# A change to a kernel

A Trainium2 kernel in Tile for eight cores. Each change is traced through the code before it is run; then its result is given, and at the end why.

## The inputs

From the reference program:

~~~python
kernel_name = 'mk_prb_d1_jaxref_r8_80b134'
~~~

The reference program's inputs, by name, type and shape, before any split over the cores:

~~~text
L0_attn_x: bfloat16 [4, 1024, 128]
L0_attn_wq: bfloat16 [128, 128]
L0_attn_bq: bfloat16 [128]
L0_attn_wk: bfloat16 [128, 128]
L0_attn_bk: bfloat16 [128]
L0_attn_wv: bfloat16 [128, 128]
L0_attn_bv: bfloat16 [128]
L0_attn_wo: bfloat16 [128, 128]
L0_attn_bo: bfloat16 [128]
L0_ffn_norm_scale: bfloat16 [128]
L0_ffn_gate_w: bfloat16 [32, 128]
L0_ffn_gate_b: bfloat16 [32]
L0_ffn_w1: bfloat16 [32, 256, 128]
L0_ffn_b1: bfloat16 [32, 256]
L0_ffn_w2: bfloat16 [32, 128, 128]
L0_ffn_b2: bfloat16 [32, 128]
~~~

## The kernel

This version passes the check below. Lines that stand in the diff are not repeated here, as marked.

~~~python
import ml_dtypes
import numpy as np
from concourse import bass, mybir
F32 = mybir.dt.float32
BF = mybir.dt.bfloat16
FH = mybir.dt.float16
ALU = mybir.AluOpType
ACT = mybir.ActivationFunctionType
AXX = mybir.AxisListType.X
NEG = -1e30
ALPHA = 1.702
SCMAX = float(7 * ALPHA / (1 + np.exp(-7 * ALPHA)))
# ... lines 13 to 19 stand in the diff
        "L0_ffn_w1": (R8, None, None),
        "L0_ffn_w2": (R8, None, None),
        "L0_ffn_b1": (R8, None),
    }
def kernel(tc, ins, outs):
    nc = tc.nc
    V, S, G, T = nc.vector, nc.scalar, nc.gpsimd, nc.tensor
    g = lambda n: ins["L0_" + n]
    bf = ml_dtypes.bfloat16
    cst = np.zeros((128, 516), np.float32)
    cst[:, :128] = np.eye(128)
    jj, pp = np.arange(130)[None, :], np.arange(128)[:, None]
    cst[:, 128:258] = np.where(jj >= pp + 2, 0, NEG)
    cst[:, 258:388] = np.where(jj <= pp, 0, NEG)
    cst[0, 388:] = -1 / 128
    cst[1, 388:] = -7 / 128
    c_id = nc.inline_tensor(cst.astype(bf), "c_id")
    rk = np.zeros((2, 3, 1024), np.float32)
    for h in range(2):
        rk[h, 0, :512] = 1
        rk[h, 1, 511] = 1
        rk[h, 0, 512:] = NEG * h
        rk[h, 1, 512] = NEG * (1 - h)
        rk[h, 2, 512:] = 1
# ... lines 44 to 157 stand in the diff
        for u in range(2):
# ... lines 159 to 286 stand in the diff
                T.matmul(sT[:, i], lhsT=xnT[:, m * 128:(m + 1) * 128], rhs=(qT if m < 4 else qTo)[:], start=True, stop=False)
                if m < 4:
                    for n in range(4):
# ... lines 290 to 354 stand in the diff
            cc.wait_inc(recv, 16, acquire=[every[:]])
        nc.sync.dma_start(out=outs[0].rearrange("b s d -> (b s d)").rearrange("(r p f) -> p r f", r=8, p=128), in_=every[:])
~~~

## The check

Each version is built for the chip and then run in the instruction-level simulator with its race detector on. The run must end, and the outputs must be finite and agree with the reference within bounds. A version can fail by a data race, a semaphore race, a deadlock, NaN or inf, wrong values, a read of memory that it has not written, or a refusal by the build. The simulator fills memory that was never written with NaN and refuses most reads of bytes that still belong to an earlier tile. Tile gives a tile its slot at its first write; tiles of one tag take their slots in the order in which the code first writes them, while other ready work may be reordered; a deadlock over slots is found when the kernel is built.

## Change 1, to the kernel above

~~~diff
--- before.py
+++ after.py
@@ -13,7 +13,6 @@
 EPS = 1e-5
 R8 = ("core_a", "core_b", "hbm")
 LAG = 2
-AHEAD = 6
 def input_shard_spec():
     return {
         "L0_attn_x": (("core_a", "core_b"), None, None),
@@ -44,114 +43,101 @@
     rk = rk[:, [2, 0, 1]]
     c_rk = nc.inline_tensor(rk.reshape(6, 1024).astype(bf), "c_rk")
     c_hf = nc.inline_tensor(np.repeat(np.array([1, 0], np.float32), 128)[:, None], "c_hf")
-    with tc.sbuf_pool(name="sb", bufs=1) as sb, tc.psum_pool(name="pw", bufs=3) as pw, tc.psum_pool(name="pm", bufs=1) as pm, tc.psum_pool(name="pa", bufs=1) as pa, tc.sbuf_pool(name="wk", bufs=4) as wk, tc.tile_pool(name="dr", bufs=1, space=bass.MemoryType.DRAM) as dr:
-        bcast = lambda ap, n: bass.AP(tensor=ap.tensor, offset=ap.offset, ap=[[0, 128], [1, n]])
-        wup = sb.tile([128, 512], BF, name="wup")
+    E = mybir.EngineType
+    with tc.sbuf_pool(name="sb", bufs=1) as sb, tc.psum_pool(name="pw", bufs=3) as pw, tc.psum_pool(name="pm", bufs=1) as pm, tc.psum_pool(name="pa", bufs=1) as pa, tc.sbuf_pool(name="wk", bufs=4) as wk, tc.tile_pool(name="dr", bufs=1, space=bass.MemoryType.DRAM) as dr, tc.manual_schedule(engines={E.PE, E.Activation, E.DVE}):
+        t_ = lambda shape, dt, name: sb.tile(shape, dt, name=name)
+        wup = t_([128, 512], BF, "wup")
         V.memset(wup[:], 0.0)
         wps = pw.tile([128, 512], F32, name="wps", tag="w")
         for i in range(9):
             T.matmul(wps[:], lhsT=wup[:, 0:128], rhs=wup[:], start=True, stop=True)
-        hh = nc.sync.partition_id() & 1
-        x = g("attn_x")[0]
-        xk = sb.tile([128, 8, 128], BF, name="xk")
-        cid = sb.tile([128, 516], BF, name="cid")
-        wat = sb.tile([128, 4, 128], BF, name="wat")
-        rkt = sb.tile([128, 1024], BF, name="rkt")
+        rkt = t_([128, 1024], BF, "rkt")
         V.memset(rkt[:], 0.0)
-        onr = sb.tile([128, 128], BF, name="onr")
+        onr = t_([128, 128], BF, "onr")
         V.memset(onr[:], 0.0)
         V.memset(onr[0:1, :], 1.0)
-        hf = sb.tile([128, 1], F32, name="hf")
-        w1n = sb.tile([128, 4, 2, 128], BF, name="w1n")
-        w2n = sb.tile([128, 4, 128], BF, name="w2n")
-        ncol = sb.tile([128, 1], BF, name="ncol")
-        bcc = sb.tile([2, 1024], BF, name="bcc")
-        gwn = sb.tile([32, 128], BF, name="gwn")
-        nsb = sb.tile([32, 128], BF, name="nsb")
-        bcol = sb.tile([128, 2], BF, name="bcol")
-        gbb = sb.tile([128, 32], BF, name="gbb")
-        bor = sb.tile([1, 128], BF, name="bor")
-        b2n = sb.tile([32, 128], BF, name="b2n")
-        wa = lambda i, n: (wat[:, i], g("attn_" + n)[:, :])
+        bcc = t_([2, 1024], BF, "bcc")
         bci = bcc[:].rearrange("p (f t) -> p f t", t=2)
         V.memset(bci[:, :, 0], 0.0)
         V.memset(bci[:, :, 1], 1.0)
+        ones1 = t_([1, 128], BF, "ones1")
+        V.memset(ones1[:], 1.0)
+        vt = t_([128, 8, 129], BF, "vt")
+        V.memset(vt[:, :, 128:129], 1.0)
+        hh = nc.sync.partition_id() & 1
+        x = g("attn_x")[0]
+        xk = t_([128, 8, 128], BF, "xk")
+        cid = t_([128, 516], BF, "cid")
+        wat = t_([128, 4, 128], BF, "wat")
+        hf = t_([128, 1], F32, "hf")
+        w1n = t_([128, 4, 2, 128], BF, "w1n")
+        w2n = t_([128, 4, 128], BF, "w2n")
+        ncol = t_([128, 1], BF, "ncol")
+        gwn = t_([32, 128], BF, "gwn")
+        nsb = t_([32, 128], BF, "nsb")
+        bcol = t_([128, 2], BF, "bcol")
+        gbb = t_([128, 32], BF, "gbb")
+        bor = t_([1, 128], BF, "bor")
+        b2n = t_([32, 128], BF, "b2n")
+        wa = lambda i, n: (wat[:, i], g("attn_" + n)[:, :])
         for o, i in [(cid[:], c_id[:, :]),
                      (w1n[:], g("ffn_w1").rearrange("e (p t) h -> p e t h", t=2)),
+                     (w2n[:], g("ffn_w2").rearrange("e h f -> h e f")),
                      (bcc[0:1, :], g("ffn_b1").rearrange("e f -> (e f)").unsqueeze(0))]:
             nc.scalar.dma_start(out=o, in_=i)
-        for o, i in [(bcol[:, 0:1], g("attn_bq")[:].unsqueeze(1)),
+        for o, i in [(gwn[:], g("ffn_gate_w")[:, :]),
+                     (nsb[:], g("ffn_norm_scale")[:].partition_broadcast(32)),
+                     (bcol[:, 0:1], g("attn_bq")[:].unsqueeze(1)),
                      (gbb[:], g("ffn_gate_b")[:].partition_broadcast(128)),
-                     (bcol[:, 1:2], g("attn_bv")[:].unsqueeze(1)),
+                     (bcol[:, 1:2], g("attn_bv")[:].unsqueeze(1))]:
+            G.dma_start(out=o, in_=i)
+        for o, i in [(xk[:, 0:4], x[bass.ds(hh * 512, 512), :].rearrange("(p n) d -> p n d", n=4)),
+                     (ncol[:], g("ffn_norm_scale")[:].unsqueeze(1)),
+                     (xk[:, 4:8], x[bass.ds(512 - hh * 512, 512), :].rearrange("(p n) d -> p n d", n=4)),
+                     wa(0, "wq"), wa(1, "wk"), wa(2, "wv"), wa(3, "wo"),
+                     (rkt[0:3], c_rk[bass.ds(hh * 3, 3), :]),
+                     (hf[:], c_hf[bass.ds(hh * 128, 128), :]),
                      (bor[:], g("attn_bo")[:].unsqueeze(0)),
                      (b2n[:], g("ffn_b2")[:, :])]:
-            G.dma_start(out=o, in_=i)
-        for o, i in [(xk[:, 0:4], x[bass.ds(hh * 512, 512), :].rearrange("(p n) d -> p n d", n=4)),
-                     (xk[:, 4:8], x[bass.ds(512 - hh * 512, 512), :].rearrange("(p n) d -> p n d", n=4)),
-                     (ncol[:], g("ffn_norm_scale")[:].unsqueeze(1)),
-                     wa(0, "wq"), wa(1, "wk"), wa(2, "wv"), wa(3, "wo"),
-                     (w2n[:], g("ffn_w2").rearrange("e h f -> h e f")),
-                     (gwn[:], g("ffn_gate_w")[:, :]),
-                     (nsb[:], g("ffn_norm_scale")[:].partition_broadcast(32)),
-                     (rkt[0:3], c_rk[bass.ds(hh * 3, 3), :]),
-                     (hf[:], c_hf[bass.ds(hh * 128, 128), :])]:
             nc.sync.dma_start(out=o, in_=i)
         idb = cid[:, 0:128]
         cfs = cid[0:2, 388:516]
-        mhalf = sb.tile([128, 8], F32, name="mhalf")
+        mhalf = t_([128, 4], F32, "mhalf")
         G.memset(mhalf[:], -0.5)
-        onesc = sb.tile([128, 128], BF, name="onesc")
+        onesc = t_([128, 128], BF, "onesc")
         G.memset(onesc[:], 1.0 / 128)
-        ti = sb.tile([128, 32], F32, name="ti")
+        ti = t_([128, 32], F32, "ti")
         G.iota(ti[:], pattern=[[1, 32]], base=0, channel_multiplier=0, allow_small_or_imprecise_dtypes=True)
-        ones1 = sb.tile([1, 128], BF, name="ones1")
-        V.memset(ones1[:], 1.0)
-        vt = sb.tile([128, 8, 129], BF, name="vt")
-        V.memset(vt[:, :, 128:129], 1.0)
-        nsc = sb.tile([128, 1], F32, name="nsc")
-        nidb = sb.tile([128, 128], BF, name="nidb")
-        V.tensor_scalar(out=nidb[:], in0=idb, scalar1=-1.0, scalar2=None, op0=ALU.mult)
-        st = sb.tile([128, 8, 6], F32, name="st")
-        mv = sb.tile([128, 8, 2], F32, name="mv")
-        ve = sb.tile([128, 12], F32, name="ve")
-        rr = sb.tile([128, 12], F32, name="rr")
-        o12 = sb.tile([128, 4], F32, name="o12")
-        nb1 = sb.tile([128, 4], F32, name="nb1")
-        xn = sb.tile([128, 8, 128], BF, name="xn")
-        tb = sb.tile([128, 4, 128], BF, name="tb")
-        xT = sb.tile([128, 512], BF, name="xT")
-        xnT = sb.tile([128, 1024], BF, name="xnT")
-        tT = sb.tile([128, 512], BF, name="tT")
-        r12 = rr[:, 4:8]
-        xtp = pw.tile([128, 512], BF, name="xtp", tag="w")
-        for i in range(4):
-            T.transpose(xtp[:, i * 128:(i + 1) * 128], xk[:, i], idb)
-        S.copy(out=xT[:], in_=xtp[:])
-        for a in (0, 4):
-            for i in range(a, a + 4):
-                V.bn_stats(out=st[:, i], in_=xk[:, i])
-                V.bn_aggr(out=mv[:, i], in_=st[:, i])
-            V.tensor_scalar(out=ve[:, a * 2:a * 2 + 4], in0=mv[:, a:a + 4, 1], scalar1=EPS, scalar2=None, op0=ALU.add)
-            G.tensor_tensor(out=rr[:, a * 2:a * 2 + 4], in0=ve[:, a * 2:a * 2 + 4], in1=mhalf[:, 0:4], op=ALU.pow)
-            if a == 0:
-                V.tensor_scalar(out=ve[:, 4:8], in0=mv[:, 0:4, 1], scalar1=1.0 + EPS, scalar2=EPS * EPS, op0=ALU.mult, op1=ALU.add)
-                G.tensor_tensor(out=r12, in0=ve[:, 4:8], in1=mhalf[:, 0:4], op=ALU.pow)
-        V.tensor_copy(out=nsc[:], in_=ncol[:, 0:1])
-        for i in range(4):
-            V.tensor_scalar(out=xn[:, i], in0=xk[:, i], scalar1=mv[:, i, 0:1], scalar2=rr[:, i:i + 1], op0=ALU.subtract, op1=ALU.mult)
-        V.tensor_tensor(out=o12[:], in0=mv[:, 0:4, 0], in1=r12, op=ALU.mult)
-        V.tensor_scalar(out=o12[:], in0=o12[:], scalar1=-1.0, scalar2=1.0, op0=ALU.mult, op1=ALU.add)
-        for i in range(4):
-            V.tensor_scalar(out=tb[:, i], in0=xk[:, i], scalar1=r12[:, i:i + 1], scalar2=o12[:, i:i + 1], op0=ALU.mult, op1=ALU.add)
-        V.scalar_tensor_tensor(out=nb1[:], in0=mv[:, 4:8, 0], scalar=-1.0, in1=rr[:, 8:12], op0=ALU.mult, op1=ALU.mult)
-        for i in range(4, 8):
-            S.activation(out=xn[:, i], in_=xk[:, i], func=ACT.Identity, scale=rr[:, i + 4:i + 5], bias=nb1[:, i - 4:i - 3])
-        mine = sb.tile([128, 4, 3, 128], BF, name="mine")
-        ws = sb.tile([128, 4, 2, 128], BF, name="ws")
+        acc = pa.tile([128, 4, 128], F32, name="acc")
+        for i in range(4):
+            T.matmul(acc[:, i], lhsT=xk[:, i], rhs=idb, start=True, stop=True)
         wt = pw.tile([128, 8, 128], BF, name="wt", tag="w")
         for e in range(4):
             for k in range(2):
                 T.transpose(wt[:, e * 2 + k], w1n[:, e, k], idb)
+        nidb = t_([128, 128], BF, "nidb")
+        V.tensor_scalar(out=nidb[:], in0=idb, scalar1=-1.0, scalar2=None, op0=ALU.mult)
+        st = t_([128, 8, 6], F32, "st")
+        mv = t_([128, 8, 2], F32, "mv")
+        ve = t_([128, 12], F32, "ve")
+        rr = t_([128, 12], F32, "rr")
+        nsc = t_([128, 1], F32, "nsc")
+        r12 = rr[:, 4:8]
+        for a in (0, 4):
+            for i in range(a, a + 4):
+                V.bn_stats(out=st[:, i], in_=xk[:, i])
+                if i > a:
+                    V.bn_aggr(out=mv[:, i - 1], in_=st[:, i - 1])
+            V.bn_aggr(out=mv[:, a + 3], in_=st[:, a + 3])
+            if a == 0:
+                V.tensor_copy(out=nsc[:], in_=ncol[:, 0:1])
+            V.tensor_scalar(out=ve[:, a * 2:a * 2 + 4], in0=mv[:, a:a + 4, 1], scalar1=EPS, scalar2=None, op0=ALU.add)
+            G.tensor_tensor(out=rr[:, a * 2:a * 2 + 4], in0=ve[:, a * 2:a * 2 + 4], in1=mhalf[:], op=ALU.pow)
+            if a == 0:
+                V.tensor_scalar(out=ve[:, 4:8], in0=mv[:, 0:4, 1], scalar1=1.0 + EPS, scalar2=EPS * EPS, op0=ALU.mult, op1=ALU.add)
+                G.tensor_tensor(out=r12, in0=ve[:, 4:8], in1=mhalf[:], op=ALU.pow)
+        mine = t_([128, 4, 3, 128], BF, "mine")
+        ws = t_([128, 4, 2, 128], BF, "ws")
         wt2 = pm.tile([128, 4, 128], BF, name="wt2", tag="m")
         for e in range(4):
             T.transpose(wt2[:, e], w2n[:, e], idb)
@@ -159,128 +145,197 @@
             S.activation(out=ws[:, u * 2:u * 2 + 2].rearrange("p e k f -> p (e k) f"), in_=wt[:, u * 4:u * 4 + 4], func=ACT.Copy, scale=nsc[:, 0:1])
         S.copy(out=mine[:, :, 2], in_=wt2[:])
         bsv = bcc[:].rearrange("p (e f t) -> p e t f", e=4, t=2)
-        W = sb.tile([128, 4, 8, 384], BF, name="W")
+        W = t_([128, 4, 8, 384], BF, "W")
+        cp = pw.tile([128, 4, 2, 128], F32, name="cp", tag="w")
+        for e in range(4):
+            T.matmul(cp[:, e], lhsT=cfs, rhs=bsv[:, e], start=(e % 2 == 0), stop=False)
+        wap = pw.tile([128, 3, 128], BF, name="wap", tag="w")
         for u in range(2):
-            cp = pw.tile([128, 2, 2, 128], F32, name="cp", tag="w")
-            for e in range(2):
-                T.matmul(cp[:, e], lhsT=cfs, rhs=bsv[:, u * 2 + e], start=(e == 0), stop=False)
-            T.matmul(cp[:], lhsT=onesc[:], rhs=ws[:, u * 2:u * 2 + 2], start=False, stop=True)
-            V.tensor_tensor(out=mine[:, u * 2:u * 2 + 2, 0:2], in0=ws[:, u * 2:u * 2 + 2], in1=cp[:], op=ALU.subtract)
+            T.matmul(cp[:, u * 2:u * 2 + 2], lhsT=onesc[:], rhs=ws[:, u * 2:u * 2 + 2], start=False, stop=True)
+            V.tensor_tensor(out=mine[:, u * 2:u * 2 + 2, 0:2], in0=ws[:, u * 2:u * 2 + 2], in1=cp[:, u * 2:u * 2 + 2], op=ALU.subtract)
         with tc.collective(replica_groups=[list(range(8))], shared_outs=[W[:]], sems=4) as cc:
             for e in range(4):
                 cc.remote_dma_broadcast_einops(W[:, e], mine[:, e].rearrange("p k f -> p (k f)"), remote_sem=cc.sems[e], repeat="R p f -> S p R f")
             for e in range(4):
                 cc.wait_inc(cc.sems[e], 16, acquire=[W[:, e]])
-        wap = pw.tile([128, 3, 128], BF, name="wap", tag="w")
+        xn = t_([128, 8, 128], BF, "xn")
+        tb = t_([128, 4, 128], BF, "tb")
+        nb1 = t_([128, 4], F32, "nb1")
+        o12 = t_([128, 4], F32, "o12")
+        xT = t_([128, 512], BF, "xT")
+        xnT = t_([128, 1024], BF, "xnT")
+        tT = t_([128, 512], BF, "tT")
+        waT = t_([128, 3, 128], BF, "waT")
+        AW = t_([128, 2, 128], BF, "AW")
+        bqk = t_([128, 1], F32, "bqk")
+        V.scalar_tensor_tensor(out=nb1[:], in0=mv[:, 0:4, 0], scalar=-1.0, in1=rr[:, 0:4], op0=ALU.mult, op1=ALU.mult)
+        for i in range(4):
+            S.activation(out=xn[:, i], in_=xk[:, i], func=ACT.Identity, scale=rr[:, i:i + 1], bias=nb1[:, i:i + 1])
+        gw32 = t_([32, 128], F32, "gw32")
+        gsum = t_([32, 2], F32, "gsum")
+        ghl = t_([32, 2, 128], BF, "ghl")
+        def tb_(i):
+            V.tensor_scalar(out=tb[:, i], in0=xk[:, i], scalar1=r12[:, i:i + 1], scalar2=o12[:, i:i + 1], op0=ALU.mult, op1=ALU.add)
+        V.tensor_tensor(out=gw32[:], in0=gwn[:], in1=nsb[:], op=ALU.mult)
+        V.tensor_tensor(out=o12[:], in0=mv[:, 0:4, 0], in1=r12, op=ALU.mult)
+        V.reduce_sum(out=gsum[:, 0:1], in_=gw32[:], axis=AXX)
+        V.tensor_scalar(out=o12[:], in0=o12[:], scalar1=-1.0, scalar2=1.0, op0=ALU.mult, op1=ALU.add)
+        V.tensor_scalar(out=gsum[:, 1:2], in0=gsum[:, 0:1], scalar1=1.0 / 128, scalar2=None, op0=ALU.mult)
+        tb_(0)
+        V.tensor_scalar(out=gw32[:], in0=gw32[:], scalar1=gsum[:, 1:2], scalar2=None, op0=ALU.subtract)
+        tb_(1)
+        V.tensor_copy(out=ghl[:, 0], in_=gw32[:])
+        tb_(2)
+        V.tensor_tensor(out=ghl[:, 1], in0=gw32[:], in1=ghl[:, 0], op=ALU.subtract)
+        tb_(3)
         for i in range(3):
             T.transpose(wap[:, i], wat[:, i], idb)
-        waT = sb.tile([128, 3, 128], BF, name="waT")
         S.copy(out=waT[:], in_=wap[:])
         aps = pw.tile([128, 257], F32, name="aps", tag="w")
+        T.matmul(aps[:, 256:257], lhsT=waT[:, 1], rhs=bcol[:, 0:1], start=True, stop=True)
         T.matmul(aps[:, 0:128], lhsT=waT[:, 0], rhs=waT[:, 1], start=True, stop=True)
         T.matmul(aps[:, 128:256], lhsT=waT[:, 2], rhs=wat[:, 3], start=True, stop=True)
-        T.matmul(aps[:, 256:257], lhsT=waT[:, 1], rhs=bcol[:, 0:1], start=True, stop=True)
-        AW = sb.tile([128, 2, 128], BF, name="AW")
         S.copy(out=AW[:].rearrange("p k f -> p (k f)"), in_=aps[:, 0:256])
-        bqk = sb.tile([128, 1], F32, name="bqk")
         V.tensor_copy(out=bqk[:], in_=aps[:, 256:257])
-        gw32 = sb.tile([32, 128], F32, name="gw32")
-        gsum = sb.tile([32, 2], F32, name="gsum")
-        V.tensor_tensor(out=gw32[:], in0=gwn[:], in1=nsb[:], op=ALU.mult)
-        V.reduce_sum(out=gsum[:, 0:1], in_=gw32[:], axis=AXX)
-        V.tensor_scalar(out=gsum[:, 1:2], in0=gsum[:, 0:1], scalar1=1.0 / 128, scalar2=None, op0=ALU.mult)
-        V.tensor_scalar(out=gw32[:], in0=gw32[:], scalar1=gsum[:, 1:2], scalar2=None, op0=ALU.subtract)
-        ghl = sb.tile([32, 2, 128], BF, name="ghl")
-        V.tensor_copy(out=ghl[:, 0], in_=gw32[:])
-        V.tensor_tensor(out=ghl[:, 1], in0=gw32[:], in1=ghl[:, 0], op=ALU.subtract)
+        for i in range(4, 8):
+            V.tensor_scalar(out=xn[:, i], in0=xk[:, i], scalar1=mv[:, i, 0:1], scalar2=rr[:, i + 4:i + 5], op0=ALU.subtract, op1=ALU.mult)
+        xnp = pw.tile([128, 8, 128], BF, name="xnp", tag="w")
+        for i in range(4):
+            T.transpose(xnp[:, i], xn[:, i], idb)
+        S.copy(out=xnT[:, 0:512], in_=xnp[:, 0:4].rearrange("p n f -> p (n f)"))
         gtp = pm.tile([128, 2, 32], BF, name="gtp", tag="m")
         for k in range(2):
             T.transpose(gtp[:, k], ghl[:, k], idb[0:32, 0:32])
-        gwT = sb.tile([128, 2, 32], BF, name="gwT")
+        gwT = t_([128, 2, 32], BF, "gwT")
         V.tensor_copy(out=gwT[:], in_=gtp[:])
-        gbf = sb.tile([128, 32], F32, name="gbf")
+        gbf = t_([128, 32], F32, "gbf")
         V.scalar_tensor_tensor(out=gbf[:], in0=ti[:], scalar=-(2.0 ** -20), in1=gbb[:], op0=ALU.mult, op1=ALU.add)
-        gps = pm.tile([128, 4, 32], F32, name="gps", tag="m")
-        for i in range(4):
-            for k in range(2):
-                T.matmul(gps[:, i], lhsT=xT[:, i * 128:(i + 1) * 128], rhs=gwT[:, k], start=(k == 0), stop=(k == 1))
-        lg = sb.tile([128, 4, 32], F32, name="lg")
-        V.tensor_tensor(out=lg[:], in0=gps[:], in1=r12.unsqueeze(2).to_broadcast([128, 4, 32]), op=ALU.mult)
-        V.tensor_tensor(out=lg[:], in0=lg[:], in1=gbf[:].unsqueeze(1).to_broadcast([128, 4, 32]), op=ALU.add)
-        m8 = sb.tile([128, 4, 8], F32, name="m8")
-        for i in range(4):
-            V.max(out=m8[:, i], in_=lg[:, i])
-        ex = sb.tile([128, 4, 32], F32, name="ex")
-        V.tensor_tensor(out=ex[:], in0=lg[:], in1=m8[:, :, 0:1].to_broadcast([128, 4, 32]), op=ALU.subtract)
-        S.activation(out=ex[:], in_=ex[:], func=ACT.Exp)
-        mk = sb.tile([128, 4, 32], F32, name="mk")
-        V.tensor_tensor(out=mk[:], in0=lg[:], in1=m8[:, :, 3:4].to_broadcast([128, 4, 32]), op=ALU.is_ge)
-        V.tensor_tensor(out=ex[:], in0=ex[:], in1=mk[:], op=ALU.mult)
-        zs = sb.tile([128, 4], F32, name="zs")
-        V.reduce_sum(out=zs[:], in_=ex[:], axis=AXX)
-        rz = sb.tile([128, 4], F32, name="rz")
-        V.reciprocal(out=rz[:], in_=zs[:])
-        comb = sb.tile([128, 4, 32], BF, name="comb")
-        V.tensor_tensor(out=comb[:], in0=ex[:], in1=rz[:].unsqueeze(2).to_broadcast([128, 4, 32]), op=ALU.mult)
-        ctp = pm.tile([32, 512], BF, name="ctp", tag="m")
-        for i in range(4):
-            T.transpose(ctp[:, i * 128:(i + 1) * 128], comb[:, i], idb)
-        cT = sb.tile([32, 512], BF, name="cT")
-        V.tensor_copy(out=cT[:], in_=ctp[:])
-        cdr = dr.tile([32, 512], BF, name="cdr")
-        nc.sync.dma_start(out=cdr[:], in_=cT[:])
-        cb = sb.tile([128, 4, 8, 512], BF, name="cb")
-        for e in range(4):
-            nc.sync.dma_start(out=cb[:, e], in_=cdr[:].rearrange("(r e) t -> e r t", e=4)[e].partition_broadcast(128))
-        xnp = pw.tile([128, 8, 128], BF, name="xnp", tag="w")
-        for i in range(8):
-            T.transpose(xnp[:, i], xn[:, i], idb)
-            if i % 4 == 3:
-                S.copy(out=xnT[:, (i - 3) * 128:(i + 1) * 128], in_=xnp[:, i - 3:i + 1].rearrange("p n f -> p (n f)"))
-        ttp = pw.tile([128, 4, 128], BF, name="ttp", tag="w")
+        ttp = pm.tile([128, 4, 128], BF, name="ttp", tag="m")
         for i in range(4):
             T.transpose(ttp[:, i], tb[:, i], idb)
         V.tensor_copy(out=tT[:], in_=ttp[:].rearrange("p n f -> p (n f)"))
         qp = pw.tile([128, 512], F32, name="qp", tag="w")
         T.matmul(qp[:], lhsT=AW[:, 0], rhs=xnT[:, 0:512], start=True, stop=True)
-        qT = sb.tile([128, 512], BF, name="qT")
+        qT = t_([128, 512], BF, "qT")
         S.activation(out=qT[:], in_=qp[:], func=ACT.Identity, bias=bqk[:, 0:1])
-        qTo = sb.tile([128, 512], BF, name="qTo")
+        for i in range(4, 8):
+            T.transpose(xnp[:, i], xn[:, i], idb)
+        S.copy(out=xnT[:, 512:1024], in_=xnp[:, 4:8].rearrange("p n f -> p (n f)"))
+        S.copy(out=xT[:], in_=acc[:].rearrange("p n f -> p (n f)"))
+        qTo = t_([128, 512], BF, "qTo")
         V.tensor_scalar(out=qTo[:], in0=qT[:], scalar1=hf[:, 0:1], scalar2=None, op0=ALU.mult)
+        cb = t_([128, 4, 8, 512], BF, "cb")
         held = {}
-        lane = lambda p: G if p % 3 != 2 and p < 14 else V
+        lane = lambda p: G if p % 4 != 3 and p < 14 else V
         def lin(p):
             e, r = divmod(p * 2, 8)
             lp = pw.tile([128, 2, 512], F32, name="lp", tag="w")
             for i in range(2):
                 T.matmul(lp[:, i], lhsT=W[:, e, r + i, 128:256], rhs=tT[:], start=True, stop=True)
-            rl = wk.tile([128, 2, 512], FH, name="rl", bufs=9)
+            rl = wk.tile([128, 2, 512], FH, name="rl", bufs=10)
             S.activation(out=rl[:], in_=lp[:], func=ACT.Relu)
-            lc = wk.tile([128, 2, 512], BF, name="lc", bufs=9)
-            V.tensor_scalar(out=lc[:], in0=rl[:], scalar1=14.0, scalar2=-6.0, op0=ALU.min, op1=ALU.add)
-            lw = wk.tile([128, 2, 512], BF, name="lw", bufs=9)
-            lane(p).tensor_tensor(out=lw[:], in0=lc[:], in1=cb[:, e, r:r + 2], op=ALU.mult)
+            held[p] = rl
+        def lcl(p):
+            lc = wk.tile([128, 2, 512], BF, name="lc", bufs=10)
+            V.tensor_scalar(out=lc[:], in0=held[p][:], scalar1=14.0, scalar2=-6.0, op0=ALU.min, op1=ALU.add)
+            held[p] = lc
+        def lwt(p):
+            e, r = divmod(p * 2, 8)
+            lw = wk.tile([128, 2, 512], BF, name="lw", bufs=10)
+            lane(p).tensor_tensor(out=lw[:], in0=held[p][:], in1=cb[:, e, r:r + 2], op=ALU.mult)
             held[p] = lw
+        def glu(p):
+            e, r = divmod(p * 2, 8)
+            gp = pw.tile([128, 2, 512], F32, name="gp", tag="w")
+            for i in range(2):
+                T.matmul(gp[:, i], lhsT=W[:, e, r + i, 0:128], rhs=tT[:], start=True, stop=True)
+            sg = wk.tile([128, 2, 512], BF, name="sg")
+            S.activation(out=sg[:], in_=gp[:], func=ACT.Silu, scale=ALPHA)
+            sc = wk.tile([128, 2, 512], BF, name="sc")
+            V.tensor_scalar(out=sc[:], in0=sg[:], scalar1=SCMAX, scalar2=1.0 / ALPHA, op0=ALU.min, op1=ALU.mult)
+            held[p] = held[p], sc
+        def mix(p):
+            lw, sc = held[p]
+            u = wk.tile([128, 2, 512], BF, name="u")
+            V.tensor_tensor(out=u[:], in0=sc[:], in1=lw[:], op=ALU.mult)
+            held[p] = u
+        def back(p):
+            e, r = divmod(p * 2, 8)
+            u = held.pop(p)
+            for i in range(2):
+                for n in range(4):
+                    T.matmul(acc[:, n], lhsT=u[:, i, n * 128:(n + 1) * 128], rhs=W[:, e, r + i, 256:384], start=False, stop=(p == 15 and i == 1 and n == 3))
         off = lambda m, n: 0 if m - n >= 2 else (2 if m - n == -3 else 1)
         bq = lambda s: cid[:, 128 + 2 - s:128 + 2 - s + 128]
         bk = lambda s: cid[:, 258 + s:258 + s + 128]
-        mxb = sb.tile([128, 4], BF, name="mxb")
-        nmp = pm.tile([1, 512], F32, name="nmp", tag="m")
-        for n in range(4):
+        mxb = t_([128, 4], BF, "mxb")
+        s0s = {}
+        def score(n):
             s0 = pw.tile([128, 1024], F32, name="s0", tag="w")
             ql = qT[:, n * 128:(n + 1) * 128]
             T.matmul(s0[:, 0:512], lhsT=ql, rhs=xnT[:, 0:512], start=True, stop=False)
-            T.matmul(s0[:, 512:1024], lhsT=qTo[:, n * 128:(n + 1) * 128], rhs=xnT[:, 512:1024], start=True, stop=False)
             for m in range(4):
                 T.matmul(s0[:, m * 128:(m + 1) * 128], lhsT=idb, rhs=bq(off(m, n)), start=False, stop=(m == 3))
+            T.matmul(s0[:, 512:1024], lhsT=qTo[:, n * 128:(n + 1) * 128], rhs=xnT[:, 512:1024], start=True, stop=False)
             T.matmul(s0[:, 512:1024], lhsT=rkt[:, n * 128:(n + 1) * 128], rhs=rkt[:, 512:1024], start=False, stop=True)
-            V.reduce_max(out=mxb[:, n:n + 1], in_=s0[:], axis=AXX)
-            lin(n)
+            s0s[n] = s0
+        def rowmax(n):
+            V.reduce_max(out=mxb[:, n:n + 1], in_=s0s[n][:], axis=AXX)
+        score(0)
+        gps = pm.tile([128, 4, 32], F32, name="gps", tag="m")
+        for i in range(4):
+            for k in range(2):
+                T.matmul(gps[:, i], lhsT=xT[:, i * 128:(i + 1) * 128], rhs=gwT[:, k], start=(k == 0), stop=(k == 1))
+        lg = t_([128, 4, 32], F32, "lg")
+        V.tensor_tensor(out=lg[:], in0=gps[:], in1=r12.unsqueeze(2).to_broadcast([128, 4, 32]), op=ALU.mult)
+        score(1)
+        rowmax(0)
+        V.tensor_tensor(out=lg[:], in0=lg[:], in1=gbf[:].unsqueeze(1).to_broadcast([128, 4, 32]), op=ALU.add)
+        lin(0)
+        m8 = t_([128, 4, 8], F32, "m8")
+        for i in range(4):
+            V.max(out=m8[:, i], in_=lg[:, i])
+        ex = t_([128, 4, 32], F32, "ex")
+        V.tensor_tensor(out=ex[:], in0=lg[:], in1=m8[:, :, 0:1].to_broadcast([128, 4, 32]), op=ALU.subtract)
+        S.activation(out=ex[:], in_=ex[:], func=ACT.Exp)
+        score(2)
+        rowmax(1)
+        mk = t_([128, 4, 32], F32, "mk")
+        V.tensor_tensor(out=mk[:], in0=lg[:], in1=m8[:, :, 3:4].to_broadcast([128, 4, 32]), op=ALU.is_ge)
+        V.tensor_tensor(out=ex[:], in0=ex[:], in1=mk[:], op=ALU.mult)
+        zs = t_([128, 4], F32, "zs")
+        V.reduce_sum(out=zs[:], in_=ex[:], axis=AXX)
+        rz = t_([128, 4], F32, "rz")
+        V.reciprocal(out=rz[:], in_=zs[:])
+        comb = t_([128, 4, 32], BF, "comb")
+        V.tensor_tensor(out=comb[:], in0=ex[:], in1=rz[:].unsqueeze(2).to_broadcast([128, 4, 32]), op=ALU.mult)
+        lin(1)
+        score(3)
+        rowmax(2)
+        ctp = pm.tile([32, 512], BF, name="ctp", tag="m")
+        for i in range(4):
+            T.transpose(ctp[:, i * 128:(i + 1) * 128], comb[:, i], idb)
+        cT = t_([32, 512], BF, "cT")
+        V.tensor_copy(out=cT[:], in_=ctp[:])
+        cdr = dr.tile([32, 512], BF, name="cdr")
+        nc.sync.dma_start(out=cdr[:], in_=cT[:])
+        for e in range(4):
+            nc.sync.dma_start(out=cb[:, e], in_=cdr[:].rearrange("(r e) t -> e r t", e=4)[e].partition_broadcast(128))
+        lin(2)
+        rowmax(3)
+        lin(3)
+        for p in range(4):
+            lcl(p)
+        nmp = pm.tile([1, 512], F32, name="nmp", tag="m")
         for n in range(4):
             T.matmul(nmp[:, n * 128:(n + 1) * 128], lhsT=mxb[:, n:n + 1], rhs=nidb[:], start=True, stop=True)
         S.copy(out=rkt[0:1, 0:512], in_=nmp[:])
-        pT = sb.tile([128, 8, 512], BF, name="pT")
-        for mm in range(4):
+        lin(4)
+        lcl(4)
+        for p in range(5):
+            lwt(p)
+        pT = t_([128, 8, 512], BF, "pT")
+        def prob(mm):
             sT = pw.tile([128, 2, 512], F32, name="sT", tag="w")
             for i in range(2):
                 m = mm * 2 + i
@@ -290,65 +345,60 @@
                         T.matmul(sT[:, i, n * 128:(n + 1) * 128], lhsT=idb, rhs=bk(off(m, n)), start=False, stop=False)
                     T.matmul(sT[:, i], lhsT=onr[:], rhs=rkt[:, 0:512], start=False, stop=True)
                 else:
-                    last_s = T.matmul(sT[:, i], lhsT=rkt[:, 512 + (m - 4) * 128:512 + (m - 3) * 128], rhs=rkt[:, 0:512], start=False, stop=True)
-            last_e = S.activation(out=pT[:, mm * 2:mm * 2 + 2], in_=sT[:], func=ACT.Exp, scale=128 ** -0.5)
-            if mm % 2:
-                lin(4 + mm // 2)
-        for j in range(2):
+                    T.matmul(sT[:, i], lhsT=rkt[:, 512 + (m - 4) * 128:512 + (m - 3) * 128], rhs=rkt[:, 0:512], start=False, stop=True)
+            S.activation(out=pT[:, mm * 2:mm * 2 + 2], in_=sT[:], func=ACT.Exp, scale=128 ** -0.5)
+        def values(j):
             vp = pm.tile([128, 4, 128], F32, name="vp", tag="m")
             for i in range(4):
                 T.matmul(vp[:, i], lhsT=xnT[:, (j * 4 + i) * 128:(j * 4 + i + 1) * 128], rhs=AW[:, 1], start=True, stop=True)
             V.tensor_copy(out=vt[:, j * 4:j * 4 + 4, 0:128], in_=vp[:])
-        res = sb.tile([128, 4, 128], F32, name="res")
+        for mm in range(4):
+            prob(mm)
+            lin(5 + mm)
+            lcl(5 + mm)
+            lwt(5 + mm)
+            if mm < 2:
+                values(mm)
+        brp = pm.tile([1, 128], F32, name="brp", tag="m")
+        T.matmul(brp[:], lhsT=bcol[:, 1:2], rhs=wat[:, 3], start=True, stop=False)
+        T.matmul(brp[:], lhsT=ones1[:, 0:1], rhs=bor[:], start=False, stop=True)
+        brw = t_([1, 128], BF, "brw")
+        S.copy(out=brw[:], in_=brp[:])
+        T.matmul(acc[:], lhsT=ones1[:], rhs=brw[:].unsqueeze(1).to_broadcast([1, 4, 128]), start=True, stop=False)
+        for n in range(4):
+            T.matmul(acc[:, n], lhsT=cT[:, n * 128:(n + 1) * 128], rhs=b2n[:], start=False, stop=False)
+        res = t_([128, 4, 128], F32, "res")
         G.tensor_tensor(out=res[:], in0=xk[:, 0:4], in1=xn[:, 0:4], op=ALU.add)
-        rzo = sb.tile([128, 4], F32, name="rzo")
+        rzo = t_([128, 4], F32, "rzo")
         def attn_out(n):
             op = pm.tile([128, 129], F32, name="op", tag="m")
             for m in range(8):
                 T.matmul(op[:], lhsT=pT[:, m, n * 128:(n + 1) * 128], rhs=vt[:, m], start=(m == 0), stop=(m == 7))
             V.reciprocal(out=rzo[:, n:n + 1], in_=op[:, 128:129])
+            return op
+        def attn_res(n, op):
             V.scalar_tensor_tensor(out=res[:, n], in0=op[:, 0:128], scalar=rzo[:, n:n + 1], in1=res[:, n], op0=ALU.mult, op1=ALU.add)
-        brp = pm.tile([1, 128], F32, name="brp", tag="m")
-        T.matmul(brp[:], lhsT=bcol[:, 1:2], rhs=wat[:, 3], start=True, stop=False)
-        T.matmul(brp[:], lhsT=ones1[:, 0:1], rhs=bor[:], start=False, stop=True)
-        brw = sb.tile([1, 128], BF, name="brw")
-        S.copy(out=brw[:], in_=brp[:])
-        acc = pa.tile([128, 4, 128], F32, name="acc")
-        T.matmul(acc[:], lhsT=ones1[:], rhs=brw[:].unsqueeze(1).to_broadcast([1, 4, 128]), start=True, stop=False)
-        for n in range(4):
-            T.matmul(acc[:, n], lhsT=cT[:, n * 128:(n + 1) * 128], rhs=b2n[:], start=False, stop=False)
-        def glu(p):
-            e, r = divmod(p * 2, 8)
-            gp = pw.tile([128, 2, 512], F32, name="gp", tag="w")
-            with tc.issue_after(last_s.ins):
-                for i in range(2):
-                    T.matmul(gp[:, i], lhsT=W[:, e, r + i, 0:128], rhs=tT[:], start=True, stop=True)
-            sg = wk.tile([128, 2, 512], BF, name="sg")
-            with tc.issue_after(last_e.ins):
-                S.activation(out=sg[:], in_=gp[:], func=ACT.Silu, scale=ALPHA)
-            sc = wk.tile([128, 2, 512], BF, name="sc")
-            V.tensor_scalar(out=sc[:], in0=sg[:], scalar1=SCMAX, scalar2=1.0 / ALPHA, op0=ALU.min, op1=ALU.mult)
-            held[p] = held[p], sc
-        def back(p):
-            e, r = divmod(p * 2, 8)
-            lw, sc = held.pop(p)
-            u = wk.tile([128, 2, 512], BF, name="u")
-            V.tensor_tensor(out=u[:], in0=sc[:], in1=lw[:], op=ALU.mult)
-            for i in range(2):
-                for n in range(4):
-                    T.matmul(acc[:, n], lhsT=u[:, i, n * 128:(n + 1) * 128], rhs=W[:, e, r + i, 256:384], start=False, stop=(p == 15 and i == 1 and n == 3))
+        AH = 9
         for p in range(16 + LAG):
-            if p + AHEAD < 16:
-                lin(p + AHEAD)
+            op = None
             if p < 16:
                 glu(p)
+            if p < 4:
+                op = attn_out(p)
+            if p + AH < 16:
+                lin(p + AH)
+                lcl(p + AH)
+            if p < 4:
+                attn_res(p, op)
+            if p + AH < 16:
+                lwt(p + AH)
+            if 1 <= p <= 16:
+                mix(p - 1)
             if p >= LAG:
                 back(p - LAG)
-            if p < 4:
-                attn_out(p)
-        ob = sb.tile([128, 512], BF, name="ob")
+        ob = t_([128, 512], BF, "ob")
         V.tensor_tensor(out=ob[:], in0=acc[:].rearrange("p n d -> p (n d)"), in1=res[:].rearrange("p n d -> p (n d)"), op=ALU.add)
-        every = sb.tile([128, 8, 512], BF, name="every")
+        every = t_([128, 8, 512], BF, "every")
         with tc.collective(replica_groups=[list(range(8))], shared_outs=[every[:]], sems=1) as cc:
             (recv,) = cc.sems
             cc.remote_dma_broadcast_einops(every[:], ob[:], remote_sem=recv, repeat="R p f -> S p R f")
~~~

### Trace

**Step 1. The diff in order.**
- Header: `AHEAD = 6` is removed; `AH = 9` is set locally later.
- Context line: `tc.manual_schedule(engines={E.PE, E.Activation, E.DVE})` is added, so these three queues keep the written order. Pool bufs stay: `pw` 3, `pm` 1, `pa` 1, `wk` 4.
- Setup: memsets move up, DMAs move between queues, `mhalf` shrinks to [128, 4], and `acc` is allocated early and holds xk transposes.
- Statistics: rearranged. `cp` becomes one [128,4,2,128] tile, and `xn`, `tb`, `nb1` change formulas.
- Middle: `ttp` is now tag "m", and the gate chain from `gps` on is interleaved with `score` and `rowmax`.
- `lin` is split into `lin`, `lcl`, `lwt`. `rl`, `lc`, `lw` get bufs=10, and `lane` uses `p % 4 != 3`.
- Tail: `glu`, `mix`, `back`, `attn_out`, `attn_res` in a new loop order; both `issue_after` blocks go.

**Step 2. New operands and names.** `AHEAD` has no remaining printed use. `mhalf[:]` is [128,4], and each pow operand is a slice of width 4 (`ve[:, 0:4]`, `4:8`, `8:12`). For `xn[:, 4..7]` the scale is `rr[:, i + 4:i + 5]`, columns 8 to 11, written by the pow of trip a=4 at `rr[:, 8:12]`. For `xn[:, 0..3]`, `nb1` is built from `mv[:, 0:4, 0]` and `rr[:, 0:4]`, which matches (x − mean)·rr. `tb` reads `r12 = rr[:, 4:8]`, written in trip a=0. No column is read unwritten.

**Step 3. PSUM size and bits.** The largest "w" tile is 4096 B, two banks; three slots take six banks. `pm` takes one (`vp` is 2048 B) and `pa` one. The total is eight, which fits. In `cp`, e=0 and e=1 fill bank 0, e=2 and e=3 bank 1; `start=(e % 2 == 0)` clears each bank once. The Trainium skill's PSUM page says a first matmul clears bits over the whole bank, and that a later one without it overwrites where bits are clear. So e=1 overwrites, and the `onesc` matmul then adds over one bank of 512 columns. The values come out right.

**Step 4. Does `acc` carry leftovers?** Four matmuls `T.matmul(acc[:, i], lhsT=xk[:, i], rhs=idb, start=True, stop=True)` leave data that a later start does not erase. `S.copy(out=xT[:], in_=acc[:]...)` reads them. Later `T.matmul(acc[:], ..., start=True, stop=False)` overwrites all 512 columns, and it is written after that copy. The tracked dependency closes it. `back` first adds in trip 2, after the bias rows.

**Step 5. Tag "w" under fixed order.** First writes run: wps, wt, cp, wap, aps, xnp, qp, s0(0), s0(1), lp0, s0(2), lp1, s0(3), lp2, lp3, lp4, then sT and lp alternating. Each needs a free slot, and has one if the third tile before it, with those ahead of that one, is free.
- xnp: cp's V subtract is earlier.
- s0(1): xnp's second copy precedes it.
- s0(2): `rowmax(0)`, which reads s0(0), precedes `score(2)`.
- lp1: `rowmax(1)`, which reads s0(1), precedes `lin(1)`.
- lp2: s0(2) is covered by `rowmax(2)`.
- lp4: s0(3) is covered by `rowmax(3)`, written before `lin(3)`.
- In the tail, gp and lp are read by their own ACT instruction at once.

No cycle arises here.

**Step 6. Tag "m" with one slot.** The order is wt2, gtp, ttp, gps, ctp, nmp, vp, vp, brp, op. Each reader is written before the next first write: `gwT` before ttp, `tT` before gps, the first `lg` before ctp, `cT` before nmp, `rkt` copy before vp. For `op`, trip p has `attn_out(p)` then `attn_res(p, op)`, and the next `attn_out` is in trip p+1. Consistent.

**Step 7. SBUF.** `cb` 32768, `W` 24576, the three ten-deep tags 61440, `sg`, `sc`, `u` 24576, `pT` and `every` 16384 make 159744 B. The other tiles come to roughly 36000 B. The sum is about 196 KB in decimal against about 212,800 B, so more than 5 KiB is spare.

**Step 8. `rl` and `lc` slots.** rl(10) in trip 1 comes ten after rl(0), read by `lcl(0)` long before. lc(10) comes ten after lc(0), read by `lwt(0)` before the loop. In general lc(p+9) comes ten after lc(p−1), and `lwt(p−1)` is always earlier. These are sound.

**Step 9. `lw` slots.** The only reader of lw(q) is `mix(q)`, on V. Before the loop, `for p in range(5): lwt(p)` and `lwt(5 + mm)` write lw(0) to lw(8), nine tiles, with no mix yet.
- Trip 0: `lwt(9)` takes the tenth slot. No mix, since `1 <= p` fails.
- Trip 1: `lwt(10)` needs lw(0), freed by `mix(0)`, which is written after it in the same trip. Is that already a cycle? `lane(10)`: 10 % 4 = 2 and 10 < 14, so G. G is outside the fixed set and a different queue. V goes on through `sc`, `lcl(10)`, `attn_res(1)` to `mix(0)`, none of which needs lw(10). G then proceeds.
- Trip 2: `lwt(11)`: 11 % 4 = 3, so V. lw(10) has taken lw(0)'s slot, so lw(1) to lw(10) hold all ten. lw(11) needs lw(1), whose reader `mix(p - 1)` = `mix(1)` stands below `lwt(p + AH)` in this trip, also on V.

**Step 10. Can anything free another slot?** lw(2) to lw(10) are read by mix(2) to mix(10), all later still. V must issue `lwt(11)` before `mix(1)`, and `lwt(11)` waits for `mix(1)`. A scheduler free to reorder could lift `mix(1)`, but `E.DVE` is in the manual set. The cycle stands on every schedule. The same shape returns at trip 5 (`lwt(14)`, V as 14 is not below 14) and trip 6.

**Step 11. Remaining tail.** `sc(p)` with four slots is freed by `mix` one trip later; `u` with four is freed by `back` one trip after mix. `mix(15)` is in trip 16 and `back(15)` in trip 17. Nothing further.

**Step 12. Weighing.** Arithmetic, PSUM bits, banks and space look consistent. The certain fault is the ten-slot `lw` tag: the eleventh-ahead tile on V waits for a later instruction of the same ordered queue. Slot cycles are found while the kernel is built, before any data moves, so this should be met first. The residual doubt is how strictly `manual_schedule` holds the written order. The forecast is a deadlock over slots.

Verdict before the run: it deadlocks (chance of passing: 6 in 100).

### Result

The version deadlocked.

~~~text
concourse.bass_interp.DeadlockException: Deadlock detected!
Tile lw_643 (needed by I-644, InstTensorTensor from kernel.py::245) is waiting for a slot of tag 'lw' (without tag= or offset=, a tile's tag is its name) of pool 'wk' (bufs=10); all of that tag's slots are held by lw_452, lw_454, lw_456, lw_458, lw_482, lw_511, lw_532, lw_547, lw_587, lw_614.
If the tiles on a line above must be live at the same time, raise bufs= for their tag or give some of them another tag.
Core 0, ins I-646, InstTensorTensor from kernel.py::260 deadlocked waiting for instruction I-644, InstTensorTensor from kernel.py::245 to start in instruction I-646
Core 0, ins I-661, InstTensorScalarPtr from kernel.py::255 deadlocked waiting for instruction I-646, InstTensorTensor from kernel.py::260 to start in instruction I-661
Core 0, ins I-671, InstReciprocal from kernel.py::377 deadlocked waiting for instruction I-661, InstTensorScalarPtr from kernel.py::255 to start in instruction I-671
Core 0, ins I-678, InstTensorScalarPtr from kernel.py::240 deadlocked waiting for instruction I-671, InstReciprocal from kernel.py::377 to start in instruction I-678
Core 0, ins I-679, InstTensorScalarPtr from kernel.py::380 deadlocked waiting for instruction I-671, InstReciprocal from kernel.py::377 to complete in instruction I-679
Core 0, ins I-679, InstTensorScalarPtr from kernel.py::380 deadlocked waiting for instruction I-678, InstTensorScalarPtr from kernel.py::240 to start in instruction I-679
Core 0, ins I-681, InstTensorTensor from kernel.py::245 deadlocked waiting for instruction I-678, InstTensorScalarPtr from kernel.py::240 to complete in instruction I-681
Core 0, ins I-681, InstTensorTensor from kernel.py::245 deadlocked waiting for instruction I-644, InstTensorTensor from kernel.py::245 to start in instruction I-681
Core 0, ins I-683, InstTensorTensor from kernel.py::260 deadlocked waiting for instruction I-679, InstTensorScalarPtr from kernel.py::380 to start in instruction I-683
[cut]
~~~

## Trying a fix

Steps 9 and 10 found it: lw_643, needed by I-644, is lw(11); lw_452 to lw_614 are lw(1) to lw(10). I-646 is `mix(1)`, held behind I-644 on V. `mix(p - 1)` must precede `lwt(p + AH)`; unlike an eleventh slot, reordering needs no space.

~~~diff
--- before.py
+++ after.py
@@ -391,8 +391,8 @@
             if p < 4:
                 attn_res(p, op)
+            if 1 <= p <= 16:
+                mix(p - 1)
             if p + AH < 16:
                 lwt(p + AH)
-            if 1 <= p <= 16:
-                mix(p - 1)
             if p >= LAG:
                 back(p - LAG)
~~~

With lw(p-1) read before lw(p+9) is first written, ten slots suffice: trip 0 takes the tenth, and each later trip frees one first. `mix(p - 1)` needs only sc(p-1), the old lw(p-1), and the slot of u(p-5), read by `back` in trip p-3. Space and PSUM are unchanged. The risk is a fault hidden by the early stop, such as a race or wrong values in the rearranged front; none shows in the printed lines. Chance of passing: 85 in 100.

The patched version passed the check.

The passing run confirms that reading `lw(p-1)` before writing `lw(p+9)` lets ten slots serve, and that no further fault was hidden; the patched version was not run on a chip. The patch cures the fault. It gives up the written order in which V's own `lwt` came ahead of `mix`. By the count, `bufs=11` on `lw` would keep that order for one more slot of 2048 B per partition; no run shown tested it.

## Why change 1 failed

The rule comes from the check's description and the message: a tile takes its slot at its first write, and V, whose written order `tc.manual_schedule` fixes, may not lift the freeing reader above that write.

Before the change, `bufs=9` matched `AHEAD = 6` and `LAG = 2`: the multiply that reads `lw` sat in `back(p - LAG)`, so at most `lw(p-2)` to `lw(p+6)`, nine tiles, were live, and V was under no manual schedule.

On a chip. The build stops while the instructions are being ordered, so no program exists and nothing reaches a chip.

The trace in hindsight. The forecast was right, and steps 9 and 10 decided it.

Step 7's "roughly 36000 B" is low. Adding the remaining printed tiles gives about 40250 B, so the total is near 200000 B of about 212,800 B. More than 5 KiB is still spare.

Step 1 is wrong to list `tb` among the tiles whose formulas change: both versions compute `xk[:, i]` times `r12` plus `o12`, and only its place in the order moves. This does not affect the forecast.

Step 12's "eleventh-ahead tile" is false: `lw(11)` is nine ahead of trip 2 and is the eleventh tile live at once.

The result settles step 12's doubt whether the manual schedule holds V's order strictly. The repeats that step 10 forecast at trips 5 and 6 were not reached in the failing run. The patched version has none, since in each trip `mix(p - 1)` now stands before `lwt(p + AH)`.

To carry over. When a change writes a tile further ahead on an engine whose order is fixed, count the tiles live at each first write up to the reader that frees the oldest. If that reader stands below the write on the same engine, or waits for the write by another path, `bufs=` must cover the new tile as well, or the wait must be broken, for instance by moving the reader above the write.
